# A change to a kernel

A Trainium2 kernel in raw Bass. Each change is traced through the code before it is run; then its result is given, and at the end why.

## The inputs

From the reference program:

~~~python
kernel_name = 'mk_seq_preln_d1_jaxref_r8_41d28f'
_drawn_inputs = setup_inputs
def setup_inputs(seed: int=0):
    np.random.seed(seed)
    _w = jnp.asarray
    def _L0_attn_setup():
        import jax, jax.numpy as jnp
        import numpy as np
        EMBED_DIM = 128
        NUM_HEADS = 8
        NUM_POINTS = 4
        B, N = (4, 1024)
        key = jax.random.key(seed)
        ks = jax.random.split(key, 8)
        C, H, P = (EMBED_DIM, NUM_HEADS, NUM_POINTS)
        sc = 1.0 / np.sqrt(C)
        x = jax.random.normal(ks[0], (B, N, C), dtype=jnp.float32)
        W_off = jax.random.normal(ks[1], (C, H * P * 2), dtype=jnp.float32) * sc
        b_off = jax.random.normal(ks[2], (H * P * 2,), dtype=jnp.float32) * 0.1
        W_attn = jax.random.normal(ks[3], (C, H * P), dtype=jnp.float32) * sc
        b_attn = jax.random.normal(ks[4], (H * P,), dtype=jnp.float32) * 0.1
        W_out = jax.random.normal(ks[5], (C, C), dtype=jnp.float32) * sc
        b_out = jax.random.normal(ks[6], (C,), dtype=jnp.float32) * 0.1
        return {'x': x, 'W_off': W_off, 'b_off': b_off, 'W_attn': W_attn, 'b_attn': b_attn, 'W_out': W_out, 'b_out': b_out}
    _L0_attn_in = _L0_attn_setup()
    def _L0_ffn_setup():
        import jax, jax.numpy as jnp
        import numpy as np
        B, S, D, M, E, K = (2, 256, 128, 176, 8, 2)
        key = jax.random.key(seed)
        k0, k1, k2, k3, k4 = jax.random.split(key, 5)
        scale = 0.02
        return {'x': jax.random.normal(k0, (B, S, D), dtype=jnp.float32), 'w_gate': jax.random.normal(k1, (D, E), dtype=jnp.float32) * scale, 'w_g': jax.random.normal(k2, (E, D, M), dtype=jnp.float32) * scale, 'w_u': jax.random.normal(k3, (E, D, M), dtype=jnp.float32) * scale, 'w_d': jax.random.normal(k4, (E, M, D), dtype=jnp.float32) * scale}
    _L0_ffn_in = _L0_ffn_setup()
    _d = {'L0_attn_x': _L0_attn_in['x'], 'L0_attn_W_off': _L0_attn_in['W_off'], 'L0_attn_b_off': _L0_attn_in['b_off'], 'L0_attn_W_attn': _L0_attn_in['W_attn'], 'L0_attn_b_attn': _L0_attn_in['b_attn'], 'L0_attn_W_out': _L0_attn_in['W_out'], 'L0_attn_b_out': _L0_attn_in['b_out'], 'L0_ffn_w_gate': _L0_ffn_in['w_gate'], 'L0_ffn_w_g': _L0_ffn_in['w_g'], 'L0_ffn_w_u': _L0_ffn_in['w_u'], 'L0_ffn_w_d': _L0_ffn_in['w_d']}
    _x0 = _d['L0_attn_x']
    _d['L0_attn_x'] = jax.random.normal(jax.random.fold_in(jax.random.key(seed), 1), (4, 512, 128), dtype=_x0.dtype)
    del _x0
    return _d
def setup_inputs(seed=0):
    import zlib
    import numpy as np
    out = dict(_drawn_inputs(seed))
    spreads = {}
    factors = {'L0_attn_b_attn': 4.986,
     'L0_attn_b_out': 5.002,
     'L0_ffn_w_gate': 8.0,
     'L0_ffn_w_g': 8.0,
     'L0_ffn_w_u': 8.0,
     'L0_ffn_w_d': 8.0}
    for name, (base, spread) in spreads.items():
        noise = np.random.default_rng([zlib.crc32(name.encode()), seed]).standard_normal(out[name].shape)
        drawn = base * np.exp(spread * noise) if base else spread * noise
        out[name] = jnp.asarray(drawn.astype(out[name].dtype))
    for name, factor in factors.items():
        out[name] = (out[name] * factor).astype(out[name].dtype)
    return out
~~~

## The kernel

This version passes the check below. Parts that the changes do not touch are left out, as marked.

~~~python
import concourse.bass as bass
from concourse import mybir
from contextlib import ExitStack
def deform_attn_then_moe(nc, x, w_off, b_off, w_attn, b_attn, w_out, b_out, w_gate, w_g, w_u, w_d, out):
    fp32, fp32r, bf16, i32 = (mybir.dt.float32, mybir.dt.float32r, mybir.dt.bfloat16, mybir.dt.int32)
    ALU = mybir.AluOpType
    ACT = mybir.ActivationFunctionType
    AX = mybir.AxisListType
    B, N, C = x.shape
    P = 128
    T = N // P
    NE, _, FM = w_g.shape
    HALL = NE * FM
    M = HALL // P
    HP = w_attn.shape[1]
    NP = 4
    NHD = HP // NP
    LO, HI = 16, C // 16
    JL = P // LO
    QL = HP // JL
    PIECES = 3
    GK = 2 * NE
    EPS = 1e-5
    LOWEST = -3.0e38
    LAG = 4
    NH = 3
    NS = 4
# ... lines 28 to 31 left out
    with ctx:
        def sb(name, shape, dt=fp32):
            return ctx.enter_context(nc.sbuf_tensor(name, shape, dt))
        def sem(name):
            return ctx.enter_context(nc.semaphore(name))
        xs = sb("xs", [P, B * T, C])
        xb = sb("xb", [P, B * T, C])
        x2 = sb("x2", [P, B * T, C])
# ... lines 40 to 52 left out
        ident = sb("ident", [P, P])
# ... lines 54 to 128 left out
        gw = sb("gw", [P, 2, N])
        ys = sb("ys", [P, N])
        def bank(name):
            return ctx.enter_context(nc.psum_tensor(name, [P, 512], fp32))
        ps_g = [bank("ps_g0"), bank("ps_g1")]
        ps_u = [bank("ps_u0"), bank("ps_u1")]
        ps_w, ps_y = bank("ps_w"), bank("ps_y")
        ps_s = [bank("ps_s0"), bank("ps_s1")]
        ld_x = [sem(f"ld_x{b}") for b in range(B)]
        ld_p, ld_wo, ld_bo, ld_wgt = map(sem, ["ld_p", "ld_wo", "ld_bo", "ld_wgt"])
        ld_w = [sem(f"ld_w{i}") for i in range(3)]
        st_out, hlo_last = sem("st_out"), sem("hlo_last")
        pool_c, ident_ok, identb_ok, sel_ok, seat_ok, spread_ok, wcat_ok, whi_ok, wlo_ok, cwp_ok, cw_ok, wgt_ok = map(
            sem, ["pool_c", "ident_ok", "identb_ok", "sel_ok", "seat_ok", "spread_ok", "wcat_ok", "whi_ok", "wlo_ok",
                  "cwp_ok", "cw_ok", "wgt_ok"])
        dve, pool = sem("dve"), sem("pool")
        (var_ok, rs_ok, nb_ok, pr_ok, sub_ok, exp_ok, tv_ok, tp_ok, tr_ok, tbd_ok, lo_ok, wt_ok) = map(sem, [
            "var_ok", "rs_ok", "nb_ok", "pr_ok", "sub_ok", "exp_ok", "tv_ok", "tp_ok", "tr_ok", "tbd_ok", "lo_ok", "wt_ok"])
        (hi_ok, xn_ok, xnp_ok, xnT_ok, prp_ok, xb_ok, eqh_ok, aw_ok, oh_ok, look_ok, ss_ok) = map(sem, [
            "hi_ok", "xn_ok", "xnp_ok", "xnT_ok", "prp_ok", "xb_ok", "eqh_ok", "aw_ok", "oh_ok", "look_ok", "ss_ok"])
        lop_ok, loT_ok = sem("lop_ok"), sem("loT_ok")
        repp_ok, rep_ok = sem("repp_ok"), sem("rep_ok")
        (varb_ok, rsb_ok, nbb_ok, xn2_ok, xn2p_ok, xhi_ok, xlo_ok, scp_ok, sc_ok, gap_ok, th_ok, g2_ok, gTp_ok,
         gT_ok, y_ok, yp_ok, out_ok) = map(sem, [
             "varb_ok", "rsb_ok", "nbb_ok", "xn2_ok", "xn2p_ok", "xhi_ok", "xlo_ok", "scp_ok", "sc_ok", "gap_ok",
             "th_ok", "g2_ok", "gTp_ok", "gT_ok", "y_ok", "yp_ok", "out_ok"])
        (pg_ok, pu_ok, pw_ok, gw_ok, sg_ok, su_ok, hh_ok, hhi_ok, hlo_ok, dn_ok) = map(sem, [
            "pg_ok", "pu_ok", "pw_ok", "gw_ok", "sg_ok", "su_ok", "hh_ok", "hhi_ok", "hlo_ok", "dn_ok"])
        TURNS = [(0, 1), (1, 2), (2, B)]
        PR_AT = {0: (ps_u[0], 0), 1: (ps_u[1], 0), 2: (ps_y, 0), 3: (ps_y, 256)}
        DIGITS_AT = {b: ps_s for b in range(B)}
        DIGITS_AT[1] = [ps_s[0], ps_s[0]]
        TURN_AT = {b: ps_s[1] for b in range(B)}
        TURN_AT[1] = ps_u[1]
        def turn(b):
            return next(i for i, (b0, b1) in enumerate(TURNS) if b < b1)
        def tiles(b0, b1):
            return slice(b0 * T, b1 * T)
        block = ctx.enter_context(nc.Block())
        @block.sync
        def _(sp):
            xv = x.rearrange("b (t p) c -> b p t c", p=P)
            sp.dma_start(xs[:, 0:T, :], xv[0]).then_inc(ld_x[0], 16)
            sp.dma_start(wp[:, 0:2 * HP], w_off).then_inc(ld_p, 16)
            sp.dma_start(wp[:, 2 * HP:3 * HP], w_attn).then_inc(ld_p, 16)
            for b in range(1, B):
                sp.dma_start(xs[:, b * T:(b + 1) * T, :], xv[b]).then_inc(ld_x[b], 16)
            sp.dma_start(raw[:, 0, :].rearrange("p (e m) -> p e m", e=NE), w_g_v).then_inc(ld_w[0], 16)
            sp.dma_start(raw[:, 1, :].rearrange("p (e m) -> p e m", e=NE), w_u_v).then_inc(ld_w[1], 16)
            sp.dma_start(raw[:, 2, :].rearrange("p (c d) -> p c d", c=M), w_d_v).then_inc(ld_w[2], 16)
            ov = out.rearrange("b (t p) c -> b p t c", p=P)
            for b in range(B):
                sp.wait_ge(out_ok, b + 1)
                sp.dma_start(ov[b], x2[:, b * T:(b + 1) * T, :]).then_inc(st_out, 16)
            sp.wait_ge(st_out, 16 * B)
        @block.gpsimd
        def _(eng):
            n = [0]
            def link(ins):
                n[0] += 1
                ins.then_inc(pool, 1)
                eng.wait_ge(pool, n[0])
            link(eng.memset(ident[:, :], 0.0))
            eng.affine_select(out=ident[:, :], in_=ident[:, :], compare_op=ALU.not_equal, fill=1.0, base=0,
                              pattern=[[-1, P]], channel_multiplier=1).then_inc(ident_ok, 1)
            eng.iota(part[:, :], pattern=[[0, 1]], base=0, channel_multiplier=1).then_inc(pool_c, 1)
            eng.iota(row_n[:, :], pattern=[[1, HP]], base=0, channel_multiplier=0).then_inc(pool_c, 1)
            eng.iota(row_hi_i[:, :, :], pattern=[[1, HI], [0, JL]], base=0, channel_multiplier=0).then_inc(pool_c, 1)
            eng.iota(rank_i[:, :], pattern=[[-1, NE]], base=NE, channel_multiplier=0).then_inc(pool_c, 1)
            eng.memset(ones[:, :], 1.0).then_inc(pool_c, 1)
            link(eng.memset(mhalf[:, :], -0.5))
            def rstd(v, m, r, t, ready, count, done):
                eng.wait_ge(ready, count)
                link(eng.tensor_scalar(v[:, t], m[:, t, 1], EPS, None, ALU.add))
                eng.tensor_tensor(r[:, t], v[:, t], mhalf[:, t], ALU.pow).then_inc(done, 1)
            def residual(b):
                t = tiles(b, b + 1)
                if b == 0:
                    eng.wait_ge(ld_bo, 16)
                eng.wait_ge(ld_x[b], 16)
                eng.tensor_tensor(xb[:, t, :], xs[:, t, :], bo[:, :].unsqueeze(1).to_broadcast([P, T, C]),
                                  ALU.add).then_inc(xb_ok, 1)
            def weights_lo(i):
                eng.wait_ge(whi_ok, i + 1)
                eng.tensor_tensor(wlo[:, i, :], raw[:, i, :], whi[:, i, :].bitcast(fp32), ALU.subtract
                                  ).then_inc(wlo_ok, 1)
            def weigh_hi(b):
                eng.wait_ge(eqh_ok, b + 1)
                eng.wait_ge(wt_ok, turn(b) + 1)
                if b >= 1:
                    eng.wait_ge(ss_ok, b)
                eng.tensor_tensor(aw[:, :, :, :], eqh[:, :, :, :],
                                  wt[:, tiles(b, b + 1), :].rearrange("p t (q j) -> p (t q) j", j=JL)
                                  .unsqueeze(2).to_broadcast([P, T * QL, HI, JL]), ALU.mult).then_inc(aw_ok, 1)
            rstd(ve, mv, rs, tiles(0, 1), var_ok, 1, rs_ok)
            residual(0)
            rstd(ve, mv, rs, tiles(1, 2), var_ok, 2, rs_ok)
            weights_lo(0)
            weigh_hi(0)
            rstd(ve, mv, rs, tiles(2, B), var_ok, 3, rs_ok)
            weights_lo(1)
            residual(1)
            rstd(veb, mvb, rsb, tiles(0, 1), varb_ok, 1, rsb_ok)
            weigh_hi(1)
            weights_lo(2)
# ... lines 234 to 252 left out
        def _(act):
# ... lines 254 to 258 left out
            A = nc.scalar.activation
            def channels(b):
                act.wait_ge(xnp_ok, b + 1)
                A(xnT[:, b, :], ps_g[b % 2][:, :], ACT.Copy).then_inc(xnT_ok, 1)
            def norm1(b):
                act.wait_ge(nb_ok, 1)
                act.wait_ge(xnp_ok, b - 1)
                for t in range(b * T, (b + 1) * T):
                    A(xn[:, t % (2 * T), :], xs[:, t, :], ACT.Identity, bias=nb[:, t:t + 1], scale=rs[:, t:t + 1]
                      ).then_inc(xn_ok, 1)
            def exps(i):
                t = tiles(*TURNS[i])
                act.wait_ge(sub_ok, i + 1)
                A(ex[:, t, :, :], ex[:, t, :, :], ACT.Exp).then_inc(exp_ok, 1)
            def weights_hi(i):
                act.wait_ge(ld_w[i], 16)
                A(whi[:, i, :], raw[:, i, :], ACT.Copy).then_inc(whi_ok, 1)
            def low_T(b):
                act.wait_ge(lop_ok, b + 1)
                if b >= 1:
                    act.wait_ge(repp_ok, QL * b)
                A(loT[:, :], TURN_AT[b][0:HP, 0:256].bitcast(bf16), ACT.Copy).then_inc(loT_ok, 1)
            def digits(b, q0, q1):
                for q in range(q0, q1):
                    act.wait_ge(repp_ok, b * QL + q + 1)
                    if b >= 1 and q == 0:
                        act.wait_ge(oh_ok, b)
                    A(rep[:, q, :], DIGITS_AT[b][q % 2][:, :], ACT.Copy).then_inc(rep_ok, 1)
            def norm2(b, h):
                act.wait_ge(nbb_ok, b)
                act.wait_ge(xn2p_ok, b)
                for t in range(b * T + h * T // 2, b * T + (h + 1) * T // 2):
                    A(xn2[:, t % T, :], x2[:, t, :], ACT.Identity, bias=nbb[:, t:t + 1], scale=rsb[:, t:t + 1]
                      ).then_inc(xn2_ok, 1)
            def x_hi(b):
                act.wait_ge(xn2p_ok, b + 1)
                if b >= 2:
                    act.wait_ge(pu_ok, M * (b - 1))
                A(xhi[:, b % 2, :], ps_s[0][:, :], ACT.Copy).then_inc(xhi_ok, 1)
            def split(b):
                act.wait_ge(gap_ok, b + 1)
                A(th[:, :], gap[:, :], ACT.Tanh, scale=0.5).then_inc(th_ok, 1)
            def gates_T(b):
                act.wait_ge(gTp_ok, b + 1)
                if b >= 2:
                    act.wait_ge(pw_ok, M * (b - 1))
                A(gT[:, b % 2, :], ps_s[1][0:GK, :], ACT.Copy).then_inc(gT_ok, 1)
            channels(0)
            weights_hi(0)
# ... lines 308 to 312 left out
            norm1(2)
            norm1(3)
            channels(2)
            channels(3)
            exps(1)
            weights_hi(2)
            x_hi(0)
            low_T(1)
            exps(2)
            act.wait_ge(ident_ok, 1)
            A(warm[:, :], ident[:, 0:1], ACT.Silu)
            digits(1, 0, 1)
            split(0)
            def high(j):
                act.wait_ge(hh_ok, j + 1)
                if j >= NS:
                    act.wait_ge(dn_ok, j - NS + 1)
                A(hhi[:, j % NS, :], hh[:, j % NH, :], ACT.Copy).then_inc(hhi_ok, 1)
            def y_out(b):
                act.wait_ge(dn_ok, M * (b + 1))
                if b >= 1:
                    act.wait_ge(yp_ok, b)
                A(ys[:, :], ps_y[:, :], ACT.Copy).then_inc(y_ok, 1)
            def gate(j):
                act.wait_ge(pw_ok, j + 1)
                if j >= 2:
                    act.wait_ge(hh_ok, j - 1)
                A(gw[:, j % 2, :], ps_w[:, :], ACT.Copy).then_inc(gw_ok, 1)
            for b in range(B):
                for m in range(M):
                    k = b * M + m
                    act.wait_ge(pg_ok, k + 1)
                    if k >= 2:
                        act.wait_ge(su_ok, k - 1)
                    A(sg[:, k % 2, :], ps_g[k % 2][:, :], ACT.Silu).then_inc(sg_ok, 1)
                    if k < 3:
                        digits(1, k + 1, k + 2)
                    if k == 1:
                        gates_T(0)
                    if k == 2:
                        gate(0)
                        gate(1)
                    if k >= 2:
                        gate(k)
                        high(k - 2)
                    if m == LAG - 1 and b >= 1:
                        y_out(b - 1)
                    if b + 1 < B:
                        if m == 0 and b >= 1:
                            digits(b + 1, 2, 4)
                        if m in (5, 5 + 1):
                            norm2(b + 1, m - 5)
                        if m == 7:
                            x_hi(b + 1)
                        if m == 9:
                            split(b + 1)
                        if m == 10:
                            gates_T(b + 1)
                    if b + 2 < B:
                        if m == 7:
                            low_T(b + 2)
                        if m == 9:
                            digits(b + 2, 0, 2)
            high(B * M - 2)
            high(B * M - 1)
            y_out(B - 1)
        @block.vector
        def _(eng):
            n = [0]
            V = nc.vector
            def did(ins):
                n[0] += 1
                ins.then_inc(dve, 1)
                return n[0]
            def after(step):
                eng.wait_ge(dve, step)
            def link(ins):
                after(did(ins))
            def stats(src, s6, m2, t0, t1):
                for t in range(t0, t1):
                    last = did(V.bn_stats(s6[:, t, :], src[:, t, :]))
                    if t > t0:
                        after(last - 2 if t > t0 + 1 else last - 1)
                        did(V.bn_aggr(m2[:, t - 1, :], s6[:, t - 1, :]))
                after(n[0] - 1)
                return V.bn_aggr(m2[:, t1 - 1, :], s6[:, t1 - 1, :])
            def normalise(dst, src, m2, r, b, done):
                for t in range(b * T, (b + 1) * T):
                    ins = V.tensor_scalar(dst[:, t % dst.shape[1], :], src[:, t, :], m2[:, t, 0:1], r[:, t:t + 1],
                                          ALU.subtract, ALU.mult)
                    ins.then_inc(done, 1)
            def neg_bias(nbias, m2, r, t, ready, count, done):
                eng.wait_ge(ready, count)
                V.scalar_tensor_tensor(out=nbias[:, t], in0=m2[:, t, 0], scalar=-1.0, in1=r[:, t],
                                       op0=ALU.mult, op1=ALU.mult).then_inc(done, 1)
            def norm1(b):
                eng.wait_ge(rs_ok, turn(b) + 1)
                if b >= 2:
                    eng.wait_ge(xnp_ok, b - 1)
                normalise(xn, xs, mv, rs, b, xn_ok)
            def norm2(b):
                eng.wait_ge(rsb_ok, b + 1)
                normalise(xn2, x2, mvb, rsb, b, xn2_ok)
            def project(i):
                b0, b1 = TURNS[i]
                eng.wait_ge(prp_ok, b1)
                u, o = PR_AT[b0]
                nt = (b1 - b0) * T
                V.tensor_tensor(pr[:, tiles(b0, b1), :],
                                u[:, o:o + nt * 2 * HP].rearrange("p (t n) -> p t n", t=nt),
                                bcat[:, :].unsqueeze(1).to_broadcast([P, nt, 2 * HP]), ALU.add).then_inc(pr_ok, 1)
                eng.wait_ge(pr_ok, i + 1)
            step = {}
            def scratch(i):
                b0, b1 = TURNS[i]
                return slice(b0 % 2 * T, (b0 % 2 + b1 - b0) * T)
            def clamp(i):
                t, c = tiles(*TURNS[i]), scratch(i)
                step["cc"] = did(V.tensor_scalar(cc[:, c, :], pr[:, t, 0:HP], C - 1.0, -float(C), ALU.min, ALU.max))
            def magnitude(i):
                t, c = tiles(*TURNS[i]), scratch(i)
                after(step["cc"])
                step["ia"] = did(V.scalar_tensor_tensor(out=ia[:, c, :], in0=cc[:, c, :], scalar=-1.0,
                                                        in1=cc[:, c, :], op0=ALU.mult, op1=ALU.max))
            def to_int(i):
                t, c = tiles(*TURNS[i]), scratch(i)
                after(step["ia"])
                step["ii"] = did(V.tensor_copy(ii[:, c, :], ia[:, c, :]))
                step["ng"] = did(V.tensor_scalar(ng[:, c, :], cc[:, c, :], -1.0, -float(C), ALU.is_le, ALU.mult))
            def rounded_up(i):
                t, c = tiles(*TURNS[i]), scratch(i)
                after(step["ii"])
                step["ig"] = did(V.tensor_tensor(ig[:, c, :], ii[:, c, :], ia[:, c, :], ALU.is_gt))
            def wrap_by(i):
                t, c = tiles(*TURNS[i]), scratch(i)
                after(step["ng"])
                step["fl"] = did(V.tensor_tensor(fl[:, c, :], ii[:, c, :], ng[:, c, :], ALU.add))
            def wrap(i):
                t, c = tiles(*TURNS[i]), scratch(i)
                after(step["fl"])
                step["cc"] = did(V.tensor_tensor(cc[:, c, :], fl[:, c, :], ig[:, c, :], ALU.subtract))
            def index(i):
                t, c = tiles(*TURNS[i]), scratch(i)
                after(step["cc"])
                step["ix"] = did(V.scalar_tensor_tensor(out=ix[:, c, :], in0=cc[:, c, :], scalar=-1.0,
                                                        in1=cc[:, c, :], op0=ALU.mult, op1=ALU.max))
            def high_digit(i):
                t, c = tiles(*TURNS[i]), scratch(i)
                after(step["ix"])
                step["ih"] = did(V.tensor_scalar(ih[:, c, :], ix[:, c, :], 4, None, ALU.arith_shift_right))
            def both_digits(i):
                t, c = tiles(*TURNS[i]), scratch(i)
                after(step["ih"])
                V.scalar_tensor_tensor(out=lo[:, t, :], in0=ih[:, c, :], scalar=-float(LO), in1=ix[:, c, :],
                                       op0=ALU.mult, op1=ALU.add).then_inc(lo_ok, 1)
                V.tensor_copy(hi[:, t, :], ih[:, c, :]).then_inc(hi_ok, 1)
            def logits(t):
                return pr[:, t, HP:2 * HP].rearrange("p t (h q) -> p t h q", q=NP)
            def points_max(i):
                t = tiles(*TURNS[i])
                step["mx"] = did(V.tensor_reduce(mx[:, t, :], logits(t), AX.X, ALU.max))
            def points_sub(i):
                t = tiles(*TURNS[i])
                after(step["mx"])
                nt = t.stop - t.start
                V.tensor_tensor(ex[:, t, :, :], logits(t), mx[:, t, :].unsqueeze(3).to_broadcast([P, nt, NHD, NP]),
                                ALU.subtract).then_inc(sub_ok, 1)
            def points_sum(i):
                t = tiles(*TURNS[i])
                eng.wait_ge(exp_ok, i + 1)
                step["sm"] = did(V.tensor_reduce(sm[:, t, :], ex[:, t, :, :], AX.X, ALU.add))
            def points_inv(i):
                t = tiles(*TURNS[i])
                after(step["sm"])
                step["sm"] = did(V.reciprocal(sm[:, t, :], sm[:, t, :]))
            def points_out(i):
                t = tiles(*TURNS[i])
                after(step["sm"])
                nt = t.stop - t.start
                V.tensor_tensor(wt[:, t, :].rearrange("p t (h q) -> p t h q", q=NP), ex[:, t, :, :],
                                sm[:, t, :].unsqueeze(3).to_broadcast([P, nt, NHD, NP]), ALU.mult
                                ).then_inc(wt_ok, 1)
            def table_in(i):
                b0, b1 = TURNS[i]
                eng.wait_ge(xnT_ok, b1)
                V.tensor_tensor(tv[:, b0:b1, :], own[:, :].unsqueeze(1).to_broadcast([P, b1 - b0, HI]),
                                xnT[:, b0:b1, 0:1].to_broadcast([P, b1 - b0, HI]), ALU.mult).then_inc(tv_ok, 1)
            def table_got(i):
                b0, b1 = TURNS[i]
                eng.wait_ge(tp_ok, i + 1)
                V.tensor_copy(tr[:, b0:b1, 0, :], ps_w[:, b0 * HI:b1 * HI].rearrange("p (b a) -> p b a", a=HI)
                              ).then_inc(tr_ok, 1)
            def table_1(i):
                b0, b1 = TURNS[i]
                eng.wait_ge(tr_ok, i + 1)
                step["t1"] = did(V.tensor_copy(t3[:, b0:b1, 0, :], tr[:, b0:b1, 0, :]))
            def table_rest(i):
                b0, b1 = TURNS[i]
                after(step["t1"])
                step["tr1"] = did(V.tensor_tensor(tr[:, b0:b1, 1, :], tr[:, b0:b1, 0, :], t3[:, b0:b1, 0, :],
                                                  ALU.subtract))
            def table_2(i):
                b0, b1 = TURNS[i]
                after(step["tr1"])
                step["t2"] = did(V.tensor_copy(t3[:, b0:b1, 1, :], tr[:, b0:b1, 1, :]))
            def table_3(i):
                b0, b1 = TURNS[i]
                after(step["t2"])
                step["t3"] = did(V.tensor_tensor(t3[:, b0:b1, 2, :], tr[:, b0:b1, 1, :], t3[:, b0:b1, 1, :],
                                                 ALU.subtract))
            def table_out(i):
                b0, b1 = TURNS[i]
                after(step["t3"])
                k = (b1 - b0) * PIECES
                V.tensor_tensor(tbd[:, b0:b1, :, :, :].rearrange("p b k a j -> p (b k) a j"),
                                own[:, :].unsqueeze(1).unsqueeze(1).to_broadcast([P, k, HI, JL]),
                                t3[:, b0:b1, :, :].rearrange("p b k a -> p (b k) a").unsqueeze(3)
                                .to_broadcast([P, k, HI, JL]), ALU.mult).then_inc(tbd_ok, 1)
            def hi_onehot(b):
                eng.wait_ge(hi_ok, turn(b) + 1)
                if b >= 1:
                    eng.wait_ge(aw_ok, b)
                V.tensor_tensor(eqh[:, :, :, :], row_hi[:, :, :].unsqueeze(1).to_broadcast([P, T * QL, HI, JL]),
                                hi[:, tiles(b, b + 1), :].rearrange("p t (q j) -> p (t q) j", j=JL)
                                .unsqueeze(2).to_broadcast([P, T * QL, HI, JL]), ALU.is_equal).then_inc(eqh_ok, 1)
            def lo_onehot(b):
                eng.wait_ge(rep_ok, QL * (b + 1))
                if b >= 1:
                    eng.wait_ge(look_ok, b * T // 2)
                V.tensor_scalar(oh[:, :, :], rep[:, :, :], col[:, 0:1], None, ALU.is_equal).then_inc(oh_ok, 1)
            def attend(b):
                eng.wait_ge(aw_ok, b + 1)
                w = QL * HI * JL
                for t in range(T):
                    if t % 2 == 0:
                        eng.wait_ge(look_ok, b * T // 2 + t // 2 + 1)
                    ins = V.tensor_tensor_reduce(junk[:, t, :], aw[:, t * QL:(t + 1) * QL, :, :]
                                                 .rearrange("p q a j -> p (q a j)"),
                                                 ps_s[t // 2][:, t % 2 * w:(t % 2 + 1) * w], 1.0, 0.0,
                                                 ALU.mult, ALU.add, ss[:, b * T + t:b * T + t + 1])
                ins.then_inc(ss_ok, 1)
            def add_attention(b):
                eng.wait_ge(ss_ok, b + 1)
                eng.wait_ge(xb_ok, b + 1)
                for u in range(b * T, (b + 1) * T):
                    ins = did(V.scalar_tensor_tensor(out=x2[:, u, :], in0=cw[:, :], scalar=ss[:, u:u + 1],
                                                     in1=xb[:, u, :], op0=ALU.mult, op1=ALU.add))
                step["x2"] = ins
            def stats2(b):
                after(step["x2"])
                stats(x2, st6b, mvb, b * T, (b + 1) * T).then_inc(varb_ok, 1)
            def x_lo(b):
                eng.wait_ge(xhi_ok, b + 1)
                if b >= 2:
                    eng.wait_ge(pu_ok, M * (b - 1))
                V.tensor_tensor(xlo[:, b % 2, :], ps_s[0][:, :], xhi[:, b % 2, :].bitcast(fp32), ALU.subtract
                                ).then_inc(xlo_ok, 1)
            def wide(v):
                return v.unsqueeze(2).to_broadcast([P, T, NE])
            def best(b):
                eng.wait_ge(scp_ok, b + 1)
                V.tensor_reduce(sc[:, :, :], ps_s[1][:, 0:T * 2 * NE].rearrange("p (t k e) -> p t e k", t=T, k=2),
                                AX.X, ALU.add).then_inc(sc_ok, 1)
                eng.wait_ge(sc_ok, b + 1)
                for t in range(T):
                    ins = V.max(top[:, t, :], sc[:, t, :])
                link(ins)
                V.tensor_tensor(gap[:, :], top[:, :, 0], top[:, :, 1], ALU.subtract).then_inc(gap_ok, 1)
                s1 = did(V.tensor_tensor(keq[:, :, :], sc[:, :, :], wide(top[:, :, 1]), ALU.is_equal))
                did(V.tensor_tensor(kgt[:, :, :], sc[:, :, :], wide(top[:, :, 1]), ALU.is_gt))
                after(s1)
                link(V.tensor_tensor(keq[:, :, :], keq[:, :, :], rank[:, :].unsqueeze(1).to_broadcast([P, T, NE]),
                                     ALU.mult))
                link(V.scalar_tensor_tensor(out=key[:, :, :], in0=kgt[:, :, :], scalar=2.0 * NE, in1=keq[:, :, :],
                                            op0=ALU.mult, op1=ALU.add))
                for t in range(T):
                    ins = V.max(tkey[:, t, :], key[:, t, :])
                link(ins)
            def chosen(b):
                did(V.tensor_tensor(both[:, :, :], key[:, :, :], wide(tkey[:, :, 1]), ALU.is_ge))
                link(V.tensor_tensor(one1[:, :, :], key[:, :, :], wide(tkey[:, :, 0]), ALU.is_ge))
                step["sign"] = did(V.scalar_tensor_tensor(out=sign[:, :, :], in0=one1[:, :, :], scalar=2.0,
                                                          in1=both[:, :, :], op0=ALU.mult, op1=ALU.subtract))
# ... lines 596 to 606 left out
            def stats1(b):
                eng.wait_ge(ld_x[b], 16)
                return stats(xs, st6, mv, b * T, (b + 1) * T)
# ... lines 610 to 622 left out
            V.tensor_copy(wcat[:, HP:2 * HP], wp[:, 2 * HP:3 * HP]).then_inc(wcat_ok, 1)
            V.tensor_copy(identb[:, :], ident[:, :]).then_inc(identb_ok, 1)
            V.tensor_scalar(seat[:, :, :], row_n[0:HP, :].unsqueeze(2).to_broadcast([HP, QL * JL, LO]),
                            col[0:HP, 3:4], None, ALU.is_equal).then_inc(seat_ok, 1)
            norm1(0)
            stats1(1).then_inc(var_ok, 1)
# ... lines 629 to 637 left out
            clamp(0)
            points_max(0)
            magnitude(0)
            points_sub(0)
            to_int(0)
            table_got(0)
            rounded_up(0)
            table_1(0)
            wrap_by(0)
            wrap(0)
            table_rest(0)
            index(0)
            table_2(0)
            high_digit(0)
            table_3(0)
            both_digits(0)
            points_sum(0)
            hi_onehot(0)
            points_inv(0)
            eng.wait_ge(ld_wgt, 16)
            table_out(0)
            points_out(0)
            did(stats1(2))
            stats1(3).then_inc(var_ok, 1)
            lo_onehot(0)
            project(1)
            clamp(1)
            points_max(1)
            magnitude(1)
            points_sub(1)
            to_int(1)
            neg_bias(nb, mv, rs, tiles(2, B), rs_ok, 3, nb_ok)
            table_in(1)
            V.tensor_copy(cw[:, :], ps_y[:, 0:C]).then_inc(cw_ok, 1)
            rounded_up(1)
            attend(0)
            eng.wait_ge(cw_ok, 1)
            add_attention(0)
            stats2(0)
            wrap_by(1)
            V.tensor_copy(wgt2[:, 0, :], wgt[:, :]).then_inc(wgt_ok, 1)
            wrap(1)
            table_got(1)
            index(1)
            eng.wait_ge(wgt_ok, 1)
            V.tensor_tensor(wgt2[:, 1, :], wgt[:, :], wgt2[:, 0, :].bitcast(fp32), ALU.subtract).then_inc(wgt_ok, 1)
            table_in(2)
            high_digit(1)
            points_sum(1)
            norm2(0)
            both_digits(1)
            project(2)
            x_lo(0)
            points_max(2)
            points_inv(1)
            table_1(1)
            points_sub(2)
            table_rest(1)
            points_out(1)
            table_2(1)
            hi_onehot(1)
            table_3(1)
            table_out(1)
            best(0)
            chosen(0)
            table_got(2)
            def emit(b):
                t = tiles(b, b + 1)
                eng.wait_ge(yp_ok, b + 1)
                V.tensor_tensor(x2[:, t, :], ps_s[0][:, :].rearrange("p (t c) -> p t c", t=T), x2[:, t, :], ALU.add
                                ).then_inc(out_ok, 1)
            def up(k):
                eng.wait_ge(sg_ok, k + 1)
                eng.wait_ge(pu_ok, k + 1)
                V.tensor_tensor(su[:, k % NH, :], sg[:, k % 2, :], ps_u[k % 2][:, :], ALU.mult).then_inc(su_ok, 1)
            def gated(k):
                eng.wait_ge(su_ok, k + 1)
                eng.wait_ge(gw_ok, k + 1)
                if k >= NH:
                    eng.wait_ge(hlo_ok, k - NH + 1)
                V.tensor_tensor(hh[:, k % NH, :], su[:, k % NH, :], gw[:, k % 2, :], ALU.mult).then_inc(hh_ok, 1)
            for b in range(B):
                for m in range(M):
                    k = b * M + m
                    if k >= 3:
                        gated(k - 1)
                    up(k)
                    if k == 0:
                        gates(0)
                        V.tensor_scalar(spread[:, :].rearrange("k (e m) -> k e m", e=NE),
                                        row_n[0:GK, 0:NE].unsqueeze(2).to_broadcast([GK, NE, FM]), col[0:GK, 1:2], None,
                                        ALU.is_equal).then_inc(spread_ok, 1)
                    if k == 1:
                        lo_onehot(1)
                        clamp(2)
                    if k == 2:
                        gated(0)
                        gated(1)
                    if b == 0:
                        if m == 1:
                            table_1(2)
                            magnitude(2)
                            table_rest(2)
                            to_int(2)
                        if m == 2:
                            rounded_up(2)
                            wrap_by(2)
                            table_2(2)
                        if m == 3:
                            wrap(2)
                            table_3(2)
                        if m == 4:
                            index(2)
                            points_sum(2)
                        if m == 5:
                            high_digit(2)
                            points_inv(2)
                        if m == 6:
                            both_digits(2)
                            points_out(2)
                        if m == 7:
                            table_out(2)
                    if b + 1 < B:
                        if m == (2 if b == 0 else 2):
                            attend(b + 1)
                        if m == (3 if b == 0 else 3):
                            add_attention(b + 1)
                        if m == 3:
                            stats2(b + 1)
                        if m == 4:
                            neg_bias(nbb, mvb, rsb, tiles(b + 1, b + 2), rsb_ok, b + 2, nbb_ok)
                        if m == 7:
                            x_lo(b + 1)
                        if m == 8:
                            best(b + 1)
                            chosen(b + 1)
                        if m == 9:
                            gates(b + 1)
                    if m == LAG + 1 and b >= 1:
                        emit(b - 1)
                    if 1 <= b < B - 1 and m == 1:
                        lo_onehot(b + 1)
                    if b + 2 < B:
                        if m == 9:
                            hi_onehot(b + 2)
            k = B * M - 1
            gated(k)
            eng.wait_ge(hhi_ok, k + 1)
            eng.wait_ge(dn_ok, k - NS + 1)
            V.tensor_tensor(hlo[:, k % NS, :], hh[:, k % NH, :], hhi[:, k % NS, :].bitcast(fp32), ALU.subtract
                            ).then_inc(hlo_last, 1)
            emit(B - 1)
        @block.tensor
        def _(pe):
            def mm(o, l, r, start=True, stop=True):
                return nc.tensor.matmul(o, l, r, start=start, stop=stop)
            def channels(b):
                if b >= 2:
                    pe.wait_ge(xnT_ok, b - 1)
                for t in range(T):
                    pe.wait_ge(xn_ok, b * T + t + 1)
                    last = nc.tensor.transpose(ps_g[b % 2][:, t * P:(t + 1) * P], xn[:, b % 2 * T + t, :], ident[:, :])
                last.then_inc(xnp_ok, 1)
            def project(b):
                pe.wait_ge(xnT_ok, b + 1)
                u, o = PR_AT[b]
                if b == 2:
                    pe.wait_ge(cw_ok, 1)
                for t in range(T):
                    last = mm(u[:, o + t * 2 * HP:o + (t + 1) * 2 * HP], xnT[:, b, t * P:(t + 1) * P],
                              wcat[:, :])
                last.then_inc(prp_ok, 1)
            def table(i):
                b0, b1 = TURNS[i]
                pe.wait_ge(tv_ok, i + 1)
                if i >= 1:
                    pe.wait_ge(tr_ok, i)
                mm(ps_w[:, b0 * HI:b1 * HI], sel_lo[:, :],
                   tv[:, b0:b1, :].rearrange("p b a -> p (b a)")).then_inc(tp_ok, 1)
            def turn_lo(b):
                pe.wait_ge(lo_ok, turn(b) + 1)
                if b == 1:
                    pe.wait_ge(pr_ok, 2)
                if b >= 2:
                    pe.wait_ge(ss_ok, b)
                for t in range(T):
                    last = nc.tensor.transpose(TURN_AT[b][0:HP, t * 64:(t + 1) * 64].bitcast(bf16),
                                               lo[:, b * T + t, :], identb[:, :])
                last.then_inc(lop_ok, 1)
            def replicate(b, q0, q1):
                for q in range(q0, q1):
                    if q == 0:
                        pe.wait_ge(loT_ok, b + 1)
                        if b >= 1:
                            pe.wait_ge(xlo_ok, b)
                    if b >= 2 and q == 1:
                        pe.wait_ge(sc_ok, b)
                    if b == 1 and q >= 1:
                        pe.wait_ge(rep_ok, QL + q)
                    elif b >= 2 and q == 3:
                        pe.wait_ge(gT_ok, b)
                    elif q >= 2:
                        pe.wait_ge(rep_ok, b * QL + q - 1)
                    mm(DIGITS_AT[b][q % 2][:, :], seat[:, q * JL:(q + 1) * JL, :].rearrange("k c b -> k (c b)"), loT[:, :]
                       ).then_inc(repp_ok, 1)
            def look(b):
# ... lines 844 to 848 left out
                for t in range(T):
                    for q in range(QL):
                        at = (t % 2) * QL * w + q * w
                        for i in range(PIECES):
                            last = mm(ps_s[t // 2][:, at:at + w], oh[:, q, t * P:(t + 1) * P],
                                      tbd[:, b, i, :, :].rearrange("p a j -> p (a j)"),
                                      start=(i == 0), stop=(i == PIECES - 1))
                    if t % 2 == 1:
                        last.then_inc(look_ok, 1)
            def turn_x(b):
                if b == 0:
                    pe.wait_ge(ss_ok, 1)
                if b >= 2:
                    pe.wait_ge(out_ok, b - 1)
                for t in range(T):
                    pe.wait_ge(xn2_ok, b * T + t + 1)
                    last = nc.tensor.transpose(ps_s[0][:, t * P:(t + 1) * P], xn2[:, t, :], ident[:, :])
                last.then_inc(xn2p_ok, 1)
            def scores(b):
                pe.wait_ge(xhi_ok, b + 1)
                pe.wait_ge(xlo_ok, b + 1)
                if 1 <= b < B - 1:
                    pe.wait_ge(loT_ok, b + 2)
                w2 = wgt2[:, :, :].rearrange("p k e -> p (k e)")
                for t in range(T):
                    at = slice(t * 2 * NE, (t + 1) * 2 * NE)
                    mm(ps_s[1][:, at], xhi[:, b % 2, t * P:(t + 1) * P], w2, start=True, stop=False)
                    last = mm(ps_s[1][:, at], xlo[:, b % 2, t * P:(t + 1) * P], w2, start=False, stop=True)
                last.then_inc(scp_ok, 1)
            def turn_g(b):
                pe.wait_ge(g2_ok, b + 1)
                if 1 <= b < B - 1:
                    pe.wait_ge(rep_ok, (b + 1) * QL + 2)
                for t in range(T):
                    last = nc.tensor.transpose(ps_s[1][0:GK, t * P:(t + 1) * P],
                                               g2[:, t, :, :].rearrange("p k e -> p (k e)").bitcast(fp32),
                                               ident[:, :])
                last.then_inc(gTp_ok, 1)
            def turn_y(b):
                pe.wait_ge(y_ok, b + 1)
                if b + 2 < B:
                    pe.wait_ge(ss_ok, b + 3)
                if b == B - 1:
                    pe.wait_ge(out_ok, b)
                for t in range(T):
                    last = nc.tensor.transpose(ps_s[0][:, t * P:(t + 1) * P], ys[:, t * P:(t + 1) * P], ident[:, :])
                last.then_inc(yp_ok, 1)
            pe.wait_ge(ident_ok, 1)
            channels(0)
            pe.wait_ge(wcat_ok, 2)
            project(0)
            pe.wait_ge(sel_ok, 1)
            table(0)
            channels(1)
            pe.wait_ge(pool_c, 5)
            pe.wait_ge(ld_wo, 16)
            mm(ps_y[:, 0:C], ones[:, :], wo[:, :]).then_inc(cwp_ok, 1)
            project(1)
            pe.wait_ge(identb_ok, 1)
            turn_lo(0)
            pe.wait_ge(seat_ok, 1)
            replicate(0, 0, QL)
            look(0)
            channels(2)
# ... lines 913 to 919 left out
            def down(j):
                c = j % M
                pe.wait_ge(hhi_ok, j + 1)
                if c == 0 and j > 0:
                    pe.wait_ge(y_ok, j // M)
                wh, wl = (w[:, 2, c * P:(c + 1) * P] for w in (whi, wlo))
                mm(ps_y[:, :], wh, hhi[:, j % NS, :], start=(c == 0), stop=False)
                mm(ps_y[:, :], wl, hhi[:, j % NS, :], start=False, stop=False)
                if j == B * M - 1:
                    pe.wait_ge(hlo_last, 1)
                else:
                    pe.wait_ge(hlo_ok, j + 1)
                mm(ps_y[:, :], wh, hlo[:, j % NS, :], start=False, stop=(c == M - 1)).then_inc(dn_ok, 1)
            def gate(k):
                if k == 0:
                    pe.wait_ge(spread_ok, 1)
                    pe.wait_ge(tr_ok, len(TURNS))
                else:
                    pe.wait_ge(gw_ok, k)
                pe.wait_ge(gT_ok, k // M + 1)
                m = k % M
                mm(ps_w[:, :], spread[:, m * P:(m + 1) * P], gT[:, k // M % 2, :]).then_inc(pw_ok, 1)
            for b in range(B):
                for m in range(M):
                    k = b * M + m
                    xh, xl = xhi[:, b % 2, :], xlo[:, b % 2, :]
                    cols = slice(m * P, (m + 1) * P)
                    for i, (ps, ok, free) in enumerate([(ps_g, pg_ok, sg_ok), (ps_u, pu_ok, su_ok)]):
                        if k >= 2:
# ... lines 949 to 976 left out
                    if k >= LAG:
                        down(k - LAG)
                    if m == LAG and b >= 1:
                        turn_y(b - 1)
                    if b + 1 < B:
                        if m == 0 and b >= 1:
                            replicate(b + 1, 2, 4)
                        if m == 2:
                            look(b + 1)
                            if k == 2:
                                gate(2)
                        if m == 7:
                            turn_x(b + 1)
                        if m == 8:
                            scores(b + 1)
                        if m == 10:
                            turn_g(b + 1)
                    if b + 2 < B:
                        if m == 7:
                            turn_lo(b + 2)
                        if m == 9:
                            replicate(b + 2, 0, 2)
            for j in range(B * M - LAG, B * M):
                down(j)
            turn_y(B - 1)
_INS = ['L0_attn_x', 'L0_attn_W_off', 'L0_attn_b_off', 'L0_attn_W_attn', 'L0_attn_b_attn', 'L0_attn_W_out',
        'L0_attn_b_out', 'L0_ffn_w_gate', 'L0_ffn_w_g', 'L0_ffn_w_u', 'L0_ffn_w_d']
def kernel(**inputs):
    import numpy as _np
    import concourse.bacc as _bacc
    from concourse import mybir as _mybir
    from concourse.bass_utils import run_bass_kernel_spmd as _run
    nc = _bacc.Bacc("TRN2", target_bir_lowering=False, num_devices=1)
    arrays, args = {}, []
    for name in _INS:
        a = _np.ascontiguousarray(inputs[name])
        arrays[f"in_{name}_dram"] = a
        args.append(nc.dram_tensor(f"in_{name}_dram", a.shape, _mybir.dt.from_np(a.dtype), kind="ExternalInput").ap())
    shape = arrays[f"in_{_INS[0]}_dram"].shape
    args.append(nc.dram_tensor("out_0_dram", shape, _mybir.dt.float32, kind="ExternalOutput").ap())
    deform_attn_then_moe(nc, *args)
    r = _run(nc, [arrays], core_ids=[0])
    return r.results[0]["out_0_dram"]
~~~

## The check

Each version is built for the chip and then run in the instruction-level simulator with its race detector on. The run must end, and the outputs must be finite and agree with the reference within bounds. A version can fail by a data race, a semaphore race, a deadlock, NaN or inf, wrong values, a read of memory that it has not written, or a refusal by the build. The simulator fills memory that was never written with NaN and refuses most reads of bytes that still belong to an earlier tile.

## Change 1, to the kernel above

~~~diff
--- before.py
+++ after.py
@@ -369,7 +369,7 @@
                         if m == 10:
                             gates_T(b + 1)
                     if b + 2 < B:
-                        if m == 7:
+                        if m == 8:
                             low_T(b + 2)
                         if m == 9:
                             digits(b + 2, 0, 2)
@@ -992,7 +992,7 @@
                         if m == 10:
                             turn_g(b + 1)
                     if b + 2 < B:
-                        if m == 7:
+                        if m == 8:
                             turn_lo(b + 2)
                         if m == 9:
                             replicate(b + 2, 0, 2)
~~~

### Trace

1. The diff has two hunks.
 - ACT loop: `low_T(b + 2)` moves from `m == 7` to `m == 8`. It reads `TURN_AT[b]`, writes `loT`, waits on `lop_ok` (and on `repp_ok`), and increments `loT_ok`.
 - PE loop: `turn_lo(b + 2)` moves from `m == 7` to `m == 8`. It reads `lo` and `identb`, writes `TURN_AT[b]`, waits on `lo_ok` and `ss_ok`, and increments `lop_ok`.

2. Constants. x is (4, 512, 128), so B = 4 and T = 4. HALL = 8 * 176 = 1408, so M = 1408 / 128 = 11 and m runs 0 to 10. HP = 32, JL = 8 and QL = 4. The moved calls run for b = 0 (argument 2) and b = 1 (argument 3). `TURN_AT[2]` and `TURN_AT[3]` are both `ps_s[1]`.

3. First hunk, ACT order. At b = 0, m = 7 ACT now does `x_hi(1)` alone. At m = 8 it does the Silu of k = 8, `gate(8)`, `high(6)` and then `low_T(2)`. At m = 9 come `split(1)` and `digits(2, 0, 2)`. `low_T(2)` waits with `act.wait_ge(lop_ok, b + 1)`, which is 3, and with `act.wait_ge(repp_ok, QL * b)`, which is 8. Does `digits(2, 0, 2)` still follow it? Yes: m = 9 comes after m = 8. `replicate(2, 0, 2)` on PE at m = 9 waits for `loT_ok` at 3, which also fits a later `low_T`. On ACT alone the order holds.

4. Second hunk, PE order within one pass. The `b + 1 < B` group comes first in the text, with `if m == 8: scores(b + 1)`. The `b + 2 < B` group follows it, now with `if m == 8: turn_lo(b + 2)`. Before the change, `turn_lo(2)` was issued at m = 7, one pass before `scores(1)`. Now `scores(1)` is issued ahead of `turn_lo(2)` in the same pass.

5. Does `scores` wait on anything that `turn_lo` feeds? Its body has `if 1 <= b < B - 1: pe.wait_ge(loT_ok, b + 2)`. For the call at b = 0 the argument is 1, and 1 <= 1 < 3 holds. The wait is therefore `loT_ok` >= 3.

6. Who brings `loT_ok` to 3? Only `A(loT[:, :], ...).then_inc(loT_ok, 1)` in `low_T`, one increment per call. `low_T(0)` and `low_T(1)` belong to the prologue (`low_T(1)` is printed; the other falls in left-out lines), giving 2. The third is `low_T(2)`, which first needs `lop_ok` >= 3. That increment comes from `last.then_inc(lop_ok, 1)` at the end of `turn_lo(2)`, and the printed loop issues it on PE after `scores(1)`.

7. The cycle: PE stands at `pe.wait_ge(loT_ok, 3)` in `scores(1)`; ACT stands at `act.wait_ge(lop_ok, 3)` in `low_T(2)` at m = 8; the instruction that would release ACT lies behind the PE wait. The Trainium skill, in its architecture overview, gives each engine its own instruction stream, synchronized only through semaphores. The reorder window on the tensor engine only pulls weight loads ahead and keeps matmuls in program order (TensorE page), so a later transpose cannot overtake the blocked `scores(1)`.

8. Can PE reach that wait at all, or does an earlier fault come first? Up to b = 0, m = 7 both queues keep their former order, less the moved calls. `turn_x(1)` at m = 7 writes `ps_s[0]`, which `turn_lo(2)` never touches. `scores(1)` first waits for `xhi_ok` >= 2 and `xlo_ok` >= 2. These come from `x_hi(1)` on ACT at m = 7 and `x_lo(1)` on DVE at m = 7, both ahead of the blocked point, so PE passes them and stops at `loT_ok`.

9. Could the removed early `turn_lo(2)` expose a race on `ps_s[1]` before the stop? In `scores(1)` the `loT_ok` wait precedes every `mm(ps_s[1][:, at], ...)`, so no write to that bank is issued. `best(1)` on DVE at m = 8 waits for `scp_ok` >= 2, which never comes; DVE stops there too. The middle trip b = 1 would repeat the pattern with `scores(2)` waiting for `loT_ok` 4, and b = 2, 3 have no moved call. Neither is reached.

10. Left-out PE lines 949 to 976 and 913 to 919 are not shown; the printed calls already place `turn_lo(2)` and `turn_lo(3)` in the loop, so the verdict rests on those. The finding is certain on every schedule: at b = 0, m = 8 PE, ACT and then DVE are expected to wait for ever, with no earlier fault in sight. The forecast is a deadlock.

Verdict before the run: it deadlocks (chance of passing: 2 in 100).

### Result

The version deadlocked.

~~~text
DeadlockException: Deadlock detected!
simulate(): machine quiescent with 33 timeline(s) still parked — deadlock:
  core 0 I-1198: parked on SemWait { wait: SyncWait { sync_type: semaphore, id: 161, ant_name: Some("scp_ok"), wait_mode: sem_ge_imm, wait_value: Some(2), wait_reg: None }, receive_overhead_ns: 7 }
  core 0 I-142: parked on SemWait { wait: SyncWait { sync_type: semaphore, id: 178, ant_name: Some("hhi_ok"), wait_mode: sem_ge_imm, wait_value: Some(8), wait_reg: None }, receive_overhead_ns: 8 }
  core 0 I-2002: parked on SemWait { wait: SyncWait { sync_type: semaphore, id: 151, ant_name: Some("loT_ok"), wait_mode: sem_ge_imm, wait_value: Some(3), wait_reg: None }, receive_overhead_ns: 29 }
[cut]
~~~

## Trying a fix

Steps 4 to 7 found this fault: the park on `loT_ok` at 3 is `scores(1)`, queued ahead of `turn_lo(2)`; the park on `scp_ok` at 2 is `best(1)` behind it. `turn_lo(b + 2)` must precede `scores(b + 1)` within m = 8, for b = 0 and 1.

~~~diff
--- before.py
+++ after.py
@@ -989,10 +989,10 @@
                             turn_x(b + 1)
                         if m == 8:
+                            if b + 2 < B:
+                                turn_lo(b + 2)
                             scores(b + 1)
                         if m == 10:
                             turn_g(b + 1)
                     if b + 2 < B:
-                        if m == 8:
-                            turn_lo(b + 2)
                         if m == 9:
                             replicate(b + 2, 0, 2)
~~~

`turn_lo(2)` needs `lo_ok` 3 and `ss_ok` 2, both from earlier DVE passes, so `low_T(2)` can release `scores(1)`. The new risk is that ACT now runs `gate(8)` and `high(6)` before `low_T(2)`: `high(6)` needs only earlier passes, while `gate(8)` needs the PE's `gate(8)`, likely in the left-out lines before `scores(1)`. The waits still order every use of `ps_s[1]` and `loT`, and b = 1 follows the same pattern, so a pass is likely. Chance of passing: 92 in 100.

The patched version passed the check.

The pass bears out the order cause; the patched version was not run on a chip. It cures the cycle with no added wait and keeps both calls at m = 8, giving up only the place of `turn_lo` after `scores`. The one moved call, with its guard, mends b = 0 and b = 1. The risk that the try calls "new" does not come from the patch: change 1 already set that order on ACT. The place of the tensor queue's `gate(8)` was a guess at left-out lines.

## Why change 1 failed

The rule that decides the case: a wait must not stand on a queue ahead of an instruction of that queue that, itself or through other engines, leads to an increment that the wait needs. Here the way leads through ACT. Before the change, `turn_lo(b + 2)` and `low_T(b + 2)` at m = 7 kept to it. By the Trainium skill's account of separate engine streams and matmuls in program order, a chip would hang as well (not run).

The trace in hindsight. The forecast was right. Steps 4 to 7 decided it, and they hold. Recounted: M = 11, QL = 4, `repp_ok` 8, `scores(2)` waiting for `loT_ok` 4. Step 3 is false as written where it says that ACT does `x_hi(1)` alone at m = 7, but it also does the Silu of k = 7, `gate(7)` and `high(5)` there. Nothing in the verdict rests on it. Step 6 rested on left-out lines for `low_T(0)`, and step 8's claim of no earlier fault rested partly on left-out tensor lines; the parked `loT_ok` 3 shows that the run reached that wait with the count still below 3, and the printed order of the calls does the rest. ACT's own park on `lop_ok` is not in the printed part of the message, but the parked `hhi_ok` 8 fits it: it needs `high(7)`, which ACT issues only at m = 9, behind `low_T(2)`. `scp_ok` 2 confirms step 9's stop of the vector queue. The trace named no second fault, and the patched version, which changes only the order on the tensor queue, showed none.

To carry over. When a call is moved, check it against every call on the same queue that it passes, in the same pass of a loop or another: neither may now wait for a count that needs, directly or through other engines, what the other signals from behind it.
